# A change to a kernel

A Trainium2 kernel in Tile for eight cores. Each change is traced through the code before it is run; then its result is given, and at the end why.

## The inputs

From the reference program:

~~~python
kernel_name = 'mk_recurrent_d2_jaxref_r8_bce96d'
~~~

The reference program's inputs, by name, type and shape, before any split over the cores:

~~~text
L0_attn_x: bfloat16 [16, 256, 128]
L0_attn_w_qkv: bfloat16 [128, 384]
L0_attn_b_qkv: bfloat16 [384]
L0_attn_w_out: bfloat16 [128, 128]
L0_attn_b_out: bfloat16 [128]
L0_attn_w1_rpe: bfloat16 [1, 32]
L0_attn_b1_rpe: bfloat16 [32]
L0_attn_w2_rpe: bfloat16 [32, 16]
L0_attn_b2_rpe: bfloat16 [16]
L0_ffn_router_weight: bfloat16 [8, 128]
L0_ffn_router_bias: bfloat16 [8]
L0_ffn_gate_up_proj: bfloat16 [8, 128, 512]
L0_ffn_gate_up_bias: bfloat16 [8, 512]
L0_ffn_down_proj: bfloat16 [8, 256, 128]
L0_ffn_down_bias: bfloat16 [8, 128]
L1_attn_qk_w: bfloat16 [128, 256]
L1_attn_qk_b: bfloat16 [256]
L1_attn_v_w: bfloat16 [128, 128]
L1_attn_cproj_w: bfloat16 [128, 128]
L1_attn_resid_gain: bfloat16 [1, 16, 1, 1]
L1_attn_skip_gain: bfloat16 [1, 16, 1, 1]
L1_attn_centre_gain: bfloat16 [1, 16, 1, 1]
L1_ffn_W: bfloat16 [128, 128]
L1_ffn_b: bfloat16 [128]
L1_ffn_V_r: bfloat16 [128, 32]
L1_ffn_C: bfloat16 [128, 32]
~~~

## The kernel

This version passes the check below.

~~~python
import math
import numpy as np
import ml_dtypes
import concourse.bass as bass
from concourse import mybir
A = mybir.ActivationFunctionType
ALU = mybir.AluOpType
AX = mybir.AxisListType
BF = mybir.dt.bfloat16
F32 = mybir.dt.float32
F16 = mybir.dt.float16
F32R = mybir.dt.float32r
PSUM = bass.MemoryType.PSUM
BIG = 3.0e38
RT8 = math.sqrt(8.0)
SB2SB = True
NWARM = 11
def input_shard_spec():
    return {"L0_attn_x": (("core_a", "core_b", "hbm"), None, None)}
def _consts():
    d = 255.0 - np.arange(512, dtype=np.float64)
    rel = np.sign(d) * np.log1p(np.abs(d))
    relc = np.broadcast_to(rel.astype(np.float32), (32, 512)).copy()
    ident = np.eye(128, dtype=np.float32)
    i = np.arange(128)
    u = np.arange(224) - 96
    m_qk = np.where(u[None, :] > (i % 32)[:, None], BIG, 0.0).astype(np.float32)
    cb = np.concatenate([ident, m_qk], axis=1).astype(ml_dtypes.bfloat16)
    k = np.arange(256)
    ut = np.where(k[:, None] <= k[None, :], -1.0 / (k[None, :] + 1.0), 0.0)
    ut = ut.reshape(2, 128, 256).transpose(1, 0, 2).reshape(128, 512).astype(np.float16)
    ones_pad = np.zeros((128, 160), np.float16)
    for g in range(4):
        ones_pad[:, 40 * g:40 * g + 8] = 1.0
    ch = np.concatenate([ut, ones_pad], axis=1)
    rep = (i % 32) // 8
    msk = np.stack([np.where(rep == 1, -1.0, 0.0), np.where(rep == 2, -1.0, 0.0)], axis=1)
    iota8 = np.broadcast_to(np.arange(8, dtype=np.float32), (128, 8))
    eps = np.full((128, 1), 1e-5)
    gm = (((i % 32) // 8)[:, None] == np.arange(4)[None, :]).astype(np.float64) / -RT8
    cf = np.concatenate([ident, msk, iota8, eps, gm], axis=1).astype(np.float32)
    return relc, cb, ch, cf
def kernel(tc, ins, outs):
    nc = tc.nc
    out = outs[0]
    relc_n, cb_n, ch_n, cf_n = _consts()
    relc_d = nc.inline_tensor(relc_n, name="c_rel")
    cb_d = nc.inline_tensor(cb_n, name="c_bf")
    ch_d = nc.inline_tensor(ch_n, name="c_h")
    cf_d = nc.inline_tensor(cf_n, name="c_f")
    from contextlib import ExitStack
    ctx = ExitStack()
    W = ctx.enter_context(tc.tile_pool(name="wts", bufs=1))
    wk = ctx.enter_context(tc.tile_pool(name="work", bufs=3))
    dr = ctx.enter_context(tc.tile_pool(name="dram", bufs=1, space=bass.MemoryType.DRAM))
    pB = ctx.enter_context(tc.tile_pool(name="pB", bufs=8, space=PSUM))
    def T(shape, dt, name):
        return W.tile(shape, dt, name=name)
    def bank():
        return pB.tile([128, 512], F32, name="B")
    mm = nc.tensor.matmul
    tr = nc.tensor.transpose
    V = nc.vector
    S = nc.scalar
    G = nc.gpsimd
    ld = nc.sync.dma_start
    x = T([128, 2, 2, 128], BF, "x")
    rp = T([33, 18], BF, "rp")
    relc = T([32, 512], F32, "relc")
    cf = T([128, 143], F32, "cf")
    idf = cf[:, 0:128]
    nmq, nmk = cf[:, 128:129], cf[:, 129:130]
    iota8 = cf[:, 130:138]
    eps = cf[:, 138:139]
    gm = cf[:, 139:143]
    wqkv = T([128, 384], BF, "wqkv")
    rows = T([128, 1024], BF, "rows")
    cb = T([128, 352], BF, "cb")
    idb = cb[:, 0:128]
    m_qk = cb[:, 128:352]
    rw = T([8, 128], BF, "rw")
    gub = T([8, 512], BF, "gub")
    dnb = T([8, 128], BF, "dnb")
    gup = T([128, 8, 512], BF, "gup")
    dwn = T([128, 8, 2, 128], BF, "dwn")
    wo = T([128, 128], BF, "wo")
    qkw = T([128, 256], BF, "qkw")
    vw = T([128, 128], BF, "vw")
    cw = T([128, 128], BF, "cw")
    fw = T([128, 128], BF, "fw")
    vc = T([128, 64], BF, "vc")
    gains = T([128, 3, 16], BF, "gains")
    qkb = T([128, 2], BF, "qkb")
    qkbf = T([128, 6], F32, "qkbf")
    idh = T([128, 128], F16, "idh")
    ch = T([128, 672], F16, "ch")
    onesp = ch[:, 512:672]
    V.memset(rows[:].bitcast(F32), 0.0)
    def row(lo, n, nm):
        ld(out=rows[0:1, lo:lo + n], in_=ins[nm].rearrange("(o j) -> o j", o=1))
    ld(out=x[:], in_=ins["L0_attn_x"].rearrange("b (p c) d -> p b c d", c=2))
    ld(out=rp[0:32, 0:1], in_=ins["L0_attn_w1_rpe"].rearrange("o j -> j o"))
    ld(out=rp[0:32, 1:2], in_=ins["L0_attn_b1_rpe"].rearrange("(j o) -> j o", o=1))
    ld(out=rp[0:32, 2:18], in_=ins["L0_attn_w2_rpe"][:, :])
    ld(out=rp[32:33, 2:18], in_=ins["L0_attn_b2_rpe"].rearrange("(o j) -> o j", o=1))
    nc.scalar.dma_start(out=relc[:], in_=relc_d[:, :])
    nc.scalar.dma_start(out=cf[:], in_=cf_d[:, :])
    nc.scalar.dma_start(out=wqkv[:], in_=ins["L0_attn_w_qkv"][:, :])
    row(0, 384, "L0_attn_b_qkv")
    ld(out=cb[:], in_=cb_d[:, :])
    ld(out=rw[:], in_=ins["L0_ffn_router_weight"][:, :])
    row(896, 8, "L0_ffn_router_bias")
    ld(out=gub[:], in_=ins["L0_ffn_gate_up_bias"][:, :])
    gsrc = ins["L0_ffn_gate_up_proj"].rearrange("e d n -> d e n")
    ld(out=gup[:, 0:2], in_=gsrc[:, 0:2])
    ld(out=gup[:, 2:8], in_=gsrc[:, 2:8])
    ld(out=dnb[:], in_=ins["L0_ffn_down_bias"][:, :])
    def late_loads():
        ld(out=dwn[:], in_=ins["L0_ffn_down_proj"].rearrange("e (p c) h -> p e c h", c=2))
        ld(out=ch[:], in_=ch_d[:, :])
        ld(out=wo[:], in_=ins["L0_attn_w_out"][:, :])
        row(384, 128, "L0_attn_b_out")
        row(512, 128, "L1_ffn_b")
        ld(out=qkb[:], in_=ins["L1_attn_qk_b"].rearrange("(c p) -> p c", p=128))
        ld(out=qkw[:], in_=ins["L1_attn_qk_w"][:, :])
        ld(out=vw[:], in_=ins["L1_attn_v_w"][:, :])
        ld(out=cw[:], in_=ins["L1_attn_cproj_w"][:, :])
        ld(out=fw[:], in_=ins["L1_ffn_W"][:, :])
        ld(out=vc[:, 0:32], in_=ins["L1_ffn_V_r"][:, :])
        ld(out=vc[:, 32:64], in_=ins["L1_ffn_C"][:, :])
        for gi, nm in enumerate(["resid", "skip", "centre"]):
            ld(out=gains[:, gi],
               in_=ins["L1_attn_%s_gain" % nm].rearrange("o h a b -> o (h a b)").broadcast_to([128, 16]))
    ones = T([128, 512], BF, "ones")
    G.memset(ones[:].bitcast(F32), float(np.array([0x3f803f80], np.uint32).view(np.float32)[0]))
    zeros = T([128, 128], BF, "zeros")
    G.memset(zeros[:], 0.0)
    def heat(banks, n):
        for bk in banks:
            mm(bk[:, 0:n], zeros[:], ones[:, 0:n], start=False, stop=False, skip_group_check=True)
    def preheat(bk, n):
        for _ in range(n):
            mm(bk[:, 256:512], zeros[:], ones[:, 0:256], start=True, stop=True, skip_group_check=True)
    hr = T([33, 512], F32, "hr")
    G.memset(hr[32:33, :], 1.0)
    wq_a = T([128, 4, 4, 4, 8], BF, "wqa")
    wk_a = T([128, 4, 4, 4, 8], BF, "wka")
    bq_a = T([128, 4, 4, 4, 8], BF, "bqa")
    bk_a = T([128, 4, 4, 4, 8], BF, "bka")
    for t in (wq_a, wk_a):
        V.memset(t[:].rearrange("d g r k i -> d (g r k i)").bitcast(F32), 0.0)
    for t in (bq_a, bk_a):
        G.memset(t[:].rearrange("d g r k i -> d (g r k i)").bitcast(F32), 0.0)
    mpad = T([128, 2, 4, 2, 4, 32], BF, "mpad")
    nm1 = T([128, 2, 3, 4, 4], F32, "nm1")
    Vp = T([128, 2, 2, 4, 160], F16, "Vp")
    Vp1 = T([128, 2, 2, 4, 160], F16, "Vp1")
    phase_a = ctx.enter_context(ExitStack())
    phase_a.enter_context(tc.manual_schedule(engines={mybir.EngineType.Activation}))
    S.preload_act_table_set("natural_log_exp_and_others")
    wps = bank()
    for _ in range(NWARM):
        mm(wps[:], ones[:, 0:128], ones[:], start=True, stop=True)
    def ln_stats(b, src, st, mv):
        for c in range(2):
            V.bn_stats(st[:, b, c], src[:, b, c])
            V.bn_aggr(mv[:, b, c], st[:, b, c])
    st0 = T([128, 2, 2, 6], F32, "st0")
    mv0 = T([128, 2, 2, 2], F32, "mv0")
    rs0 = T([128, 2, 2], F32, "rs0")
    xn = T([128, 2, 2, 128], F32, "xn")
    xh = T([128, 2, 256], F16, "xh")
    xl = T([128, 2, 256], F16, "xl")
    for b in range(2):
        ln_stats(b, x, st0, mv0)
    rpf = T([33, 18], F32, "rpf")
    V.tensor_copy(rpf[0:32, 0:2], rp[0:32, 0:2])
    V.tensor_scalar(rpf[:, 2:18], rp[:, 2:18], RT8, None, ALU.mult)
    S.activation(hr[0:32, :], relc[:], A.Relu, bias=rpf[0:32, 1:2], scale=rpf[0:32, 0:1])
    gps = bank()
    mm(gps[0:16, :], rpf[:, 2:18], hr[:], start=True, stop=True)
    S.activation(rs0[:], mv0[:, :, :, 1], A.Ln, bias=eps)
    S.activation(rs0[:], rs0[:], A.Exp, scale=-0.5)
    ghl = T([16, 2, 512], BF, "ghl")
    S.activation(ghl[:, 0], gps[0:16, :], A.Copy)
    V.tensor_tensor(ghl[:, 1], gps[0:16, :], ghl[:, 0], ALU.subtract)
    hank = []
    if SB2SB:
        for g in range(4):
            w = T([128, 992], BF, "hank%d" % g)
            s = ghl[g:g + 1]
            ps_ = s.ap[0][0]
            src = bass.AP(s.tensor, s.offset, [[4 * ps_, 4], [1, 32], [1, 992]])
            ld(out=w[:], in_=src)
            hank.append(w)
    else:
        gd = dr.tile([16, 2, 512], BF, name="gd")
        ld(out=gd[:], in_=ghl[:])
        for g in range(4):
            w = T([128, 992], BF, "hank%d" % g)
            base = gd[g]
            src = bass.AP(base.tensor, base.offset, [[4096, 4], [1, 32], [1, 992]])
            ld(out=w[:], in_=src)
            hank.append(w)
    late_loads()
    for b in range(2):
        tp = bank()
        for c in range(2):
            V.tensor_scalar(xn[:, b, c], x[:, b, c], mv0[:, b, c, 0:1], rs0[:, b, c:c + 1], ALU.subtract, ALU.mult)
            tr(tp[:, c * 128:(c + 1) * 128], xn[:, b, c], idf)
        src_v = tp[:, 0:256].rearrange("d (c p) -> d c p", c=2)
        hv = xh[:, b].rearrange("d (p c) -> d c p", c=2)
        S.activation(hv, src_v, A.Copy)
        V.tensor_tensor(xl[:, b].rearrange("d (p c) -> d c p", c=2), src_v, hv, ALU.subtract)
    xh2 = xh[:].rearrange("d b t -> d (b t)")
    xl2 = xl[:].rearrange("d b t -> d (b t)")
    for rep in range(3):
        V.tensor_copy(wq_a[:, :, :, rep, :], wqkv[:, 0:128].rearrange("d (r g i) -> d g r i", r=4, g=4))
        V.tensor_copy(wk_a[:, :, :, rep, :], wqkv[:, 128:256].rearrange("d (r g i) -> d g r i", r=4, g=4))
        G.tensor_copy(bq_a[0:1, :, :, rep, :], rows[0:1, 0:128].rearrange("d (r g i) -> d g r i", r=4, g=4))
        G.tensor_copy(bk_a[0:1, :, :, rep, :], rows[0:1, 128:256].rearrange("d (r g i) -> d g r i", r=4, g=4))
    G.memset(bk_a[0:1, :, :, 3, 0:1], -1.0)
    zero32 = lambda t: G.memset(t, 0.0)
    zero32(mpad[:].rearrange("p b g t r i -> p (b g t r i)").bitcast(F32))
    zero32(Vp[:].rearrange("p b k r i -> p (b k r i)").bitcast(F32))
    zero32(Vp1[:].rearrange("p b k r i -> p (b k r i)").bitcast(F32))
    dnb2 = T([8, 128], F16, "dnb2")
    rwT = T([128, 8], BF, "rwT")
    gb = T([128, 2, 2, 8], F32, "gb")
    lg = T([128, 4, 8], F32, "lg")
    t8 = T([128, 4, 8], F32, "t8")
    ix = T([128, 4, 8], mybir.dt.uint32, "ix")
    ixf = T([128, 4, 8], F32, "ixf")
    ex = T([128, 4, 8], F32, "ex")
    sm = T([128, 4], F32, "sm")
    mk = T([128, 4, 8], F32, "mk")
    cwt = T([128, 4, 8], F32, "cwt")
    cwT = T([8, 512], F16, "cwT")
    cwb = T([128, 8, 512], F16, "cwb")
    cwd = dr.tile([8, 512], F16, name="cwd")
    def router_logits():
        tps = bank()[:].bitcast(BF)
        tr(tps[:, 0:8], rw[:], idb[0:8, 0:8])
        for k, off in enumerate([0, 256]):
            for c in range(2):
                tr(tps[:, 8 + 16 * k + 8 * c:16 + 16 * k + 8 * c], gub[:, off + c:off + 256:2], idb[0:8, 0:8])
        V.tensor_copy(rwT[:], tps[:, 0:8])
        V.tensor_scalar(gb[:, 0], tps[:, 8:24].rearrange("p (c e) -> p c e", c=2), 1.702, None, ALU.mult)
        V.tensor_scalar(gb[:, 1], tps[:, 24:40].rearrange("p (c e) -> p c e", c=2), 1.0, None, ALU.add)
        lps = bank()
        for b in range(2):
            for c in range(2):
                o = lps[:, 16 * b + 8 * c:16 * b + 8 * c + 8]
                mm(o, xh[:, b, c:256:2], rwT[:], start=True, stop=False)
                mm(o, xl[:, b, c:256:2], rwT[:], start=False, stop=False)
                mm(o, ones[:, 0:128], rows[:, 896:904], start=False, stop=True)
        V.tensor_copy(lg[:], lps[:, 0:32].rearrange("p (t e) -> p t e", t=4))
        for t in range(4):
            V.max(t8[:, t], lg[:, t])
        V.tensor_tensor(ex[:], lg[:], t8[:, :, 0:1].broadcast_to([128, 4, 8]), ALU.subtract)
        S.activation(ex[:], ex[:], A.Exp)
        for t in range(4):
            V.max_index(ix[:, t], t8[:, t], lg[:, t])
        V.tensor_copy(ixf[:], ix[:])
        for t in range(4):
            V.tensor_scalar(mk[:, t], iota8, ixf[:, t, 0:1], None, ALU.is_equal)
            V.scalar_tensor_tensor(mk[:, t], iota8, ixf[:, t, 1:2], mk[:, t], ALU.is_equal, ALU.add)
        V.tensor_reduce(out=sm[:], in_=ex[:], axis=AX.X, op=ALU.add)
        V.reciprocal(sm[:], sm[:])
        V.tensor_tensor(cwt[:], ex[:], mk[:], ALU.mult)
        V.tensor_tensor(cwt[:], cwt[:], sm[:].unsqueeze(2).broadcast_to([128, 4, 8]), ALU.mult)
    def router_bc():
        ps = bank()
        for t in range(4):
            tr(ps[0:8, 128 * t:128 * t + 128], cwt[:, t], idf)
        cv = cwT[:].rearrange("e (b p c) -> e b c p", b=2, c=2)
        V.tensor_scalar(cv, ps[0:8, :].rearrange("e (b c p) -> e b c p", b=2, c=2), 1.0 / 1.702, None, ALU.mult)
        V.tensor_scalar(dnb2[:], dnb[:], 1.702, None, ALU.mult)
        ld(out=cwd[:], in_=cwT[:])
        ld(out=cwb[:], in_=bass.AP(cwd[:].tensor, cwd[:].offset, [[0, 128], [512, 8], [1, 512]]))
    Qa = [T([128, 2, 256], F32R, "qa%d" % g) for g in range(4)]
    Ka = [T([128, 2, 256], F32R, "ka%d" % g) for g in range(4)]
    def proj(g):
        for which in range(2):
            wa, ba = (wq_a, bq_a) if which == 0 else (wk_a, bk_a)
            ps = bank()
            lw = wa[:, g].rearrange("d r k i -> d (r k i)")
            lb = ba[:, g].rearrange("d r k i -> d (r k i)")
            rev = slice(None, None, -1) if which == 0 else slice(None)
            mm(ps[:], lw, xh[:, :, rev], start=True, stop=False)
            mm(ps[:], lw, xl[:, :, rev], start=False, stop=False)
            mm(ps[:], lb, ones[:], start=False, stop=True)
            hi = wk.tile([128, 512], F32R, name="qkhi", bufs=2)
            S.activation(hi[:], ps[:], A.Copy)
            dst = (Qa if which == 0 else Ka)[g]
            V.scalar_tensor_tensor(dst[:].rearrange("p b t -> p (b t)"), hi[:].bitcast(F32), nmq if which == 0 else nmk, ps[:], ALU.mult, ALU.add)
    def vproj():
        for b in range(2):
            ps = bank()
            for kt in range(2):
                o = ps[:, 128 * kt:128 * kt + 128]
                mm(o, xh[:, b, 128 * kt:128 * kt + 128], wqkv[:, 256:384], start=True, stop=False)
                mm(o, ones[:, 0:128], rows[:, 256:384], start=False, stop=True)
            for kt in range(2):
                V.tensor_copy(
                    Vp[:, b, kt].rearrange("p r (g i) -> p r g i", g=4)[:, :, :, 0:8],
                    ps[:, 128 * kt:128 * kt + 128].rearrange("p (r g i) -> p r g i", r=4, g=4))
    def id32(r):
        return idb[32 * r:32 * r + 32, 32 * r:32 * r + 32]
    ALL = ((0, 1, 2, 3),)
    HALF = ALL
    def bias_mm(banks, g, rs):
        for a in range(2):
            for j in range(4):
                for r in rs:
                    w = hank[g][32 * r:32 * r + 32, 512 * a + 32 * j:512 * a + 32 * j + 384]
                    src = bass.AP(w.tensor, w.offset, [list(w.ap[0]), [128, 2], [1, 256]])
                    mm(banks[r][32 * j:32 * j + 32, :].rearrange("p (k t) -> p k t", k=2), id32(r), src,
                       start=False, stop=(a == 1), skip_group_check=True)
    def mask_mm(banks, mt):
        for j in range(4):
            for r in range(4):
                ps = banks[r][32 * j:32 * j + 32, 0:384]
                dst = bass.AP(ps.tensor, ps.offset, [list(ps.ap[0]), [256, 2], [1, 128]])
                src = mt[32 * r:32 * r + 32, 96 - 32 * j:224 - 32 * j].unsqueeze(1).broadcast_to([32, 2, 128])
                mm(dst, id32(r), src, start=False, stop=True, skip_group_check=True)
    bk = {}
    def p1_l0(b, g, parts=HALF):
        banks = [bank() for _ in range(4)]
        q, k = Qa[g], Ka[g]
        for rs in parts:
            for qt in range(2):
                for r in rs:
                    p0 = 32 * r
                    mm(banks[r][:, 256 * qt:256 * qt + 256], q[p0:p0 + 32, b, 128 * qt:128 * qt + 128], k[p0:p0 + 32, b, :],
                       start=(qt == 0), stop=False, skip_group_check=True)
            bias_mm(banks, g, rs)
            if b == 0 and g == 3:
                heat([banks[r] for r in rs], 512)
        bk[b, g] = banks
    def rd_l0(b, g):
        banks = bk[b, g]
        for r in range(4):
            V.tensor_reduce(out=mpad[:, b, g, :, r, 24], in_=banks[r][:].rearrange("p (t k) -> p t k", t=2), axis=AX.X, op=ALU.max)
    def pass1_l0(b, g):
        p1_l0(b, g, ALL)
        rd_l0(b, g)
    mts = {}
    def m_rows(key, mp, b, g2):
        ps = bank()[:].bitcast(BF)
        for i in range(2):
            for qt in range(2):
                tr(ps[:, 256 * i + 128 * qt:256 * i + 128 * qt + 128], mp[:, b, g2 + i, qt].rearrange("p r i -> p (r i)"), idb)
        for i in range(2):
            V.tensor_tensor(Qa[g2 + i][:, b], Qa[g2 + i][:, b].bitcast(F32), ps[:, 256 * i:256 * i + 256], ALU.add)
    pts = {}
    def qk2_l0(b, g, hot=0):
        banks = [bank() for _ in range(4)]
        q, k = Qa[g], Ka[g]
        for rs in HALF:
            for kt in range(2):
                for r in rs:
                    p0 = 32 * r
                    mm(banks[r][:, 256 * kt:256 * kt + 256], k[p0:p0 + 32, b, 128 * kt:128 * kt + 128], q[p0:p0 + 32, b, :],
                       start=(kt == 0), stop=False, skip_group_check=True)
                    if hot and kt == 0 and r < 3:
                        heat([banks[r]] * (1, 1, 3)[r], 256)
            bias_mm(banks, g, rs)
        bk["q", b, g] = banks
    def ep(key, lo=0, hi=4):
        for r in range(lo, hi):
            if r % 2 == 0:
                pt = wk.tile([128, 1024], F16, name="pt", bufs=12)
            h = pt[:, 512 * (r % 2):512 * (r % 2) + 512]
            S.activation(h, bk[key][r][:], A.Exp, scale=1.0 / RT8)
            pts.setdefault(key, []).append(h)
    def pv_l0(b, g, O):
        tiles = pts["q", b, g]
        for kt in range(2):
            for r in range(4):
                st = (g == 0 and kt == 0)
                rhs = tiles[r][:, 256 * kt:256 * kt + 256]
                mm(O[32 * r:32 * r + 32, 0:256], Vp[:, b, kt, r, 32 * g:32 * g + 32], rhs, start=st,
                   stop=(g == 3 and kt == 1), skip_group_check=True)
            for r in range(4):
                rhs = tiles[r][:, 256 * kt:256 * kt + 256]
                mm(O[32 * r:32 * r + 32, 256:512], onesp[:, 32 * g:32 * g + 32], rhs, start=False,
                   stop=(g == 3 and kt == 1), skip_group_check=True)
    OT = T([128, 2, 256], F16, "OT")
    def recip(O):
        rc = wk.tile([128, 256], F32, name="rc", bufs=2)
        S.activation(rc[:], O[:, 256:512], A.Ln)
        S.activation(rc[:], rc[:], A.Exp, scale=-1.0)
        return rc
    def rcp(O):
        return recip(O)
    def ot0(b, O, rc):
        V.tensor_tensor(OT[:, b, ::-1], O[:, 0:256], rc[:], ALU.mult)
    act = T([128, 8, 2, 512], F16, "act")
    gg = T([128, 2, 2, 128], F32, "gg")
    z7 = 7.0 * 1.702
    glu7 = z7 / (1.0 + math.exp(-z7))
    gls, ubs = {}, {}
    def moe_up(e):
        gl = wk.tile([128, 2, 512], F16, name="gl", bufs=6)
        ub = wk.tile([128, 2, 512], F16, name="ub", bufs=6)
        for c in range(2):
            ps = bank()
            mm(ps[:], gup[:, e, c:256:2], xh2, start=True, stop=True)
            S.activation(gl[:, c], ps[:], A.Silu, bias=gb[:, 0, c, e:e + 1], scale=1.702)
        for c in range(2):
            ps = bank()
            mm(ps[:], gup[:, e, 256 + c:512:2], xh2, start=True, stop=True)
            S.activation(ub[:, c], ps[:], A.Identity, bias=gb[:, 1, c, e:e + 1])
        gls[e], ubs[e] = gl, ub
    def moe_weight(e):
        gl, ub = gls[e], ubs[e]
        V.tensor_scalar(gl[:], gl[:], glu7, None, ALU.min)
        V.tensor_scalar(ub[:], ub[:], -6.0, 8.0, ALU.max, ALU.min)
        (G if e in (1, 3) else V).tensor_tensor(gl[:], gl[:], cwb[:, e].unsqueeze(1).broadcast_to([128, 2, 512]), ALU.mult)
        (G if e < 7 else V).tensor_tensor(act[:, e], ub[:], gl[:], ALU.mult)
    def sig_exp(sg):
        S.activation(sg, sg, A.Exp, scale=-1.0)
        S.activation(sg, sg, A.Ln, bias=1.0)
        S.activation(sg, sg, A.Exp, scale=-1.0)
    sg0 = [T([128, 256], F32, "sg0_%d" % b) for b in range(2)]
    Y = {}
    def moe_down(b, h):
        if h == 0:
            Y[b] = bank()
        ps = Y[b]
        if h == 0:
            for c in range(2):
                o = ps[:, 128 * c:128 * c + 128]
                mm(o, cwT[:, 256 * b + c:256 * b + 256:2], dnb2[:], start=(c == 0), stop=False, skip_group_check=True)
        for e in range(4 * h, 4 * h + 4):
            for c in range(2):
                o = ps[:, 128 * c:128 * c + 128]
                for ci in range(2):
                    mm(o, act[:, e, ci, 256 * b + c:256 * b + 256:2], dwn[:, e, ci], start=False,
                       stop=(e == 7 and ci == 1), skip_group_check=True)
    def moe_y(b):
        V.tensor_copy(gg[:, b].rearrange("p c d -> p (c d)"), Y[b][:, 0:256])
        V.tensor_scalar(sg0[b][:], gg[:, b].rearrange("p c d -> p (c d)"), -44.0, None, ALU.max)
    def gate_mul(b):
        f = gg[:, b].rearrange("p c d -> p (c d)")
        V.tensor_tensor(f, f, sg0[b][:], ALU.mult)
    x1 = T([128, 2, 2, 128], F32, "x1")
    def resid_pe(b, n=0):
        ps = bank()
        preheat(ps, n)
        for c in range(2):
            o = ps[:, 128 * c:128 * c + 128]
            mm(o, OT[:, b, c:256:2], wo[:], start=True, stop=False)
            mm(o, ones[:, 0:128], rows[:, 384:512], start=False, stop=True)
        return ps
    def resid_v(b, ps):
        t = wk.tile([128, 2, 128], F32, name="r0")
        V.tensor_tensor(t[:], gg[:, b], ps[:, 0:256].rearrange("p (c d) -> p c d", c=2), ALU.mult)
        V.tensor_tensor(x1[:, b], t[:], x[:, b], ALU.add)
        ln_stats(b, x1, st1, mv1)
    vct = T([32, 256], BF, "vct")
    vsk = T([128, 2, 128], F16, "vsk")
    weff = T([128, 128], BF, "weff")
    def l1_weights():
        V.tensor_copy(qkbf[:, 0:2], qkb[:])
        V.tensor_scalar(qkbf[:, 2:6], gm, qkbf[:, 1:2], None, ALU.mult)
        G.tensor_copy(idh[:], idf)
        vct_ps = bank()[:].bitcast(BF)
        tr(vct_ps[0:32, 0:128], vc[:, 0:32], idb)
        tr(vct_ps[0:32, 128:256], vc[:, 32:64], idb)
        V.tensor_copy(vct[:], vct_ps[0:32, 0:256])
        we_ps = bank()
        mm(we_ps[:, 0:128], fw[:], idb, start=True, stop=False)
        mm(we_ps[:, 0:128], vct[:, 0:128], vct[:, 128:256], start=False, stop=True)
        for i in range(2):
            G.tensor_tensor(vsk[:, i].rearrange("p (h i) -> p h i", i=8), vw[:].rearrange("p (h i) -> p h i", i=8),
                            gains[:, 1 + i].unsqueeze(2).broadcast_to([128, 16, 8]), ALU.mult)
        V.tensor_copy(weff[:], we_ps[:, 0:128])
    zh = T([128, 2, 256], F16, "zh")
    QK1 = [T([128, 5, 256], F32R, "qk1_%d" % b) for b in range(2)]
    Vs1 = T([128, 2, 2, 128], F16, "Vs1")
    g1 = T([128, 2, 2, 128], F32, "g1")
    st1 = T([128, 2, 2, 6], F32, "st1")
    mv1 = T([128, 2, 2, 2], F32, "mv1")
    rs1 = T([128, 2, 2], F32, "rs1")
    zn = T([128, 2, 2, 128], F16, "zn")
    def rs_a(b):
        S.activation(rs1[:, b], mv1[:, b, :, 1], A.Ln, bias=eps)
        S.activation(rs1[:, b], rs1[:, b], A.Exp, scale=-0.5)
    def zn_v(b):
        for c in range(2):
            V.tensor_scalar(zn[:, b, c], x1[:, b, c], mv1[:, b, c, 0:1], rs1[:, b, c:c + 1], ALU.subtract, ALU.mult)
    def zt_pe(b, n=0):
        tp = bank()
        preheat(tp, n)
        tp = tp[:].bitcast(F16)
        for c in range(2):
            tr(tp[:, c * 128:(c + 1) * 128], zn[:, b, c], idh[:])
        return tp
    def zh_v(b, tp):
        V.tensor_copy(zh[:, b].rearrange("d (p c) -> d c p", c=2), tp[:, 0:256].rearrange("d (c p) -> d c p", c=2))
    def qk1_pe(b, two=False, n=0):
        ps = bank()
        if two:
            pa = bank()
            for _ in range(n):
                mm(pa[:, 0:256], zeros[:], ones[:, 0:256], start=True, stop=True, skip_group_check=True)
        mm(ps[:, 0:256], qkw[:, 0:128], zh[:, b], start=True, stop=True)
        mm(ps[:, 256:512], qkw[:, 128:256], zh[:, b], start=True, stop=True)
        if not two:
            return ps
        mm(pa[:, 256:512], qkw[:, 128:256], zh[:, b], start=True, stop=True)
        return ps, pa
    def qk1_v(b, ps, i):
        if i == 0:
            V.tensor_scalar(QK1[b][:, 0], ps[:, 0:256], qkbf[:, 0:1], None, ALU.add)
        else:
            V.tensor_scalar(QK1[b][:, i], ps[:, 256:512], qkbf[:, 1:2], gm[:, i - 1:i], ALU.add, ALU.mult)
    def qk1_a(b, ps, i):
        if i == 0:
            S.activation(QK1[b][:, 0], ps[:, 0:256], A.Identity, bias=qkbf[:, 0:1])
        else:
            S.activation(QK1[b][:, i], ps[:, 256:512], A.Identity, bias=qkbf[:, 1 + i:2 + i], scale=gm[:, i - 1:i])
    def v_pe(b):
        ps = bank()
        for kt in range(2):
            zk = zh[:, b, 128 * kt:128 * kt + 128]
            mm(ps[:, 128 * kt:128 * kt + 128], zk, vw[:], start=True, stop=True)
            mm(ps[:, 256 + 128 * kt:384 + 128 * kt], zk, vsk[:, 1], start=True, stop=True)
        return ps
    def v_v(b, ps):
        for kt in range(2):
            V.tensor_tensor(
                Vp1[:, b, kt].rearrange("p r (g i) -> p r g i", g=4)[:, :, :, 0:8],
                ps[:, 128 * kt:128 * kt + 128].rearrange("p (r g i) -> p r g i", r=4, g=4),
                gains[:, 0].rearrange("p (r g) -> p r g", r=4).unsqueeze(3).broadcast_to([128, 4, 4, 8]), ALU.mult)
        S.activation(Vs1[:, b].rearrange("p k d -> p (k d)"), ps[:, 256:512], A.Copy)
    sk = T([128, 2, 256], F16, "sk")
    def skip_pe(b):
        ps = bank()
        mm(ps[:, 0:256], Vs1[:, b, 0], ch[:, 0:256], start=True, stop=False)
        mm(ps[:, 0:256], Vs1[:, b, 1], ch[:, 256:512], start=False, stop=False)
        mm(ps[:, 0:256], vsk[:, 0], zh[:, b], start=False, stop=True)
        return ps
    def skip_a(b, ps):
        S.activation(sk[:, b], ps[:, 0:256], A.Copy)
    sg1 = T([128, 512], F32, "sg1")
    g1f = g1[:].rearrange("p b c d -> p (b c d)")
    def gate_pe():
        ps = bank()
        for b in range(2):
            for c in range(2):
                o = ps[:, 256 * b + 128 * c:256 * b + 128 * c + 128]
                mm(o, zh[:, b, c:256:2], weff[:], start=True, stop=False)
                mm(o, ones[:, 0:128], rows[:, 512:640], start=False, stop=True)
        return ps
    def gate_v(ps):
        S.activation(g1f, ps[:], A.Copy)
    def gate_max():
        V.tensor_scalar(sg1[:], g1f, -44.0, None, ALU.max)
    def diag(bk, j, u):
        v = bk[32 * j:32 * j + 32, :]
        if u == 0:
            return v.rearrange("p (n t) -> p n t", t=128)
        return v.rearrange("p (n k t) -> p n k t", k=2, t=128)[:, :, 1]
    def mask_l1(banks, mt, u, rs):
        for j in range(4):
            for r in rs:
                src = mt[32 * r:32 * r + 32, 96 - 32 * j:224 - 32 * j].unsqueeze(1).broadcast_to([32, 4 if u == 0 else 2, 128])
                mm(diag(banks[r], j, u), id32(r), src, start=False, stop=True, skip_group_check=True)
    def p1_l1(b, u, rs):
        banks = {r: bank() for r in rs}
        q, k = QK1[b][:, 0], QK1[b]
        for r in rs:
            p0 = 32 * r
            if u == 0:
                mm(banks[r][:].rearrange("p (g t) -> p g t", g=4), q[p0:p0 + 32, 0:128], k[p0:p0 + 32, 1:5, 0:128],
                   start=True, stop=False, skip_group_check=True)
            else:
                mm(banks[r][:].rearrange("p (g t) -> p g t", g=2), q[p0:p0 + 32, 128:256], k[p0:p0 + 32, 2 * u - 1:2 * u + 1, :],
                   start=True, stop=False, skip_group_check=True)
        mask_l1(banks, m_qk, u, rs)
        bk.setdefault((1, b, u), {}).update(banks)
    def rd_l1(b, u, lo=0, hi=4):
        banks = bk[1, b, u]
        n = 4 if u == 0 else 2
        for r in range(lo, hi):
            V.tensor_reduce(out=nm1[:, b, u, r, 0:n], in_=banks[r][:].rearrange("p (g t) -> p g t", g=n), axis=AX.X, op=ALU.min)
    Pq = {}
    def ep1(b, u, lo=0, hi=4):
        banks = bk[1, b, u]
        n = 4 if u == 0 else 2
        w = 512 // n
        for r in range(lo, hi):
            p = wk.tile([128, 512], F16, name="pq", bufs=8)
            for i in range(n):
                S.activation(p[:, w * i:w * i + w], banks[r][:, w * i:w * i + w], A.Exp, scale=-1.0, bias=nm1[:, b, u, r, i:i + 1])
            Pq[b, u, r] = p
    def tp1(b, u, h, n=0):
        ps = bank()
        preheat(ps, n)
        ps = ps[:].bitcast(F16)
        for i in range(2):
            for k in range(4):
                c = 512 * i + 128 * k
                tr(ps[:, c:c + 128], Pq[b, u, 2 * h + i][:, 128 * k:128 * k + 128], idh[:])
        return ps
    def cp1(b, u, h, ps, eng):
        pt = wk.tile([128, 1024], F16, name="pt", bufs=12)
        if eng == 0:
            V.tensor_copy(pt[:], ps)
        else:
            S.activation(pt[:], ps, A.Copy)
        pts.setdefault(("q1", b, u), []).extend([pt[:, 0:512], pt[:, 512:1024]])
    def pv_l1(b, u, O):
        tiles = pts["q1", b, u]
        q0 = 0 if u == 0 else 128
        for n in range(4):
            g, kt = (n, 0) if u == 0 else (2 * u - 2 + n // 2, n % 2)
            for r in range(4):
                rhs = tiles[r][:, 128 * n:128 * n + 128]
                mm(O[32 * r:32 * r + 32, q0:q0 + 128], Vp1[:, b, kt, r, 32 * g:32 * g + 32], rhs, start=(u == 0 and n == 0),
                   stop=False, skip_group_check=True)
            for r in range(4):
                rhs = tiles[r][:, 128 * n:128 * n + 128]
                mm(O[32 * r:32 * r + 32, 256 + q0:384 + q0], onesp[:, 32 * g:32 * g + 32], rhs, start=False,
                   stop=(u == 2 and n == 3), skip_group_check=True)
    x2 = T([128, 2, 256], BF, "x2")
    every = [T([128, 8, 256], BF, "every%d" % b) for b in range(2)]
    def o1_v(b, O, rc):
        o1 = wk.tile([128, 256], F16, name="o1", bufs=2)
        V.tensor_tensor(o1[:], O[:, 0:256], rc[:], ALU.mult)
        return o1
    def out0(b):
        ps = bank()
        for c in range(2):
            mm(ps[:, 128 * c:128 * c + 128], sk[:, b, c:256:2], cw[:], start=(c == 0), stop=False, skip_group_check=True)
        return ps
    def out1(b, ps, o1):
        for c in range(2):
            mm(ps[:, 128 * c:128 * c + 128], o1[:, c:256:2], cw[:], start=False, stop=(c == 1), skip_group_check=True)
    def fin_v(b, ps):
        t = wk.tile([128, 256], F32, name="fin", bufs=2)
        V.tensor_tensor(t[:], ps[:, 0:256], g1[:, b].rearrange("p c d -> p (c d)"), ALU.mult)
        V.tensor_tensor(x2[:, b], t[:], x1[:, b].rearrange("p c d -> p (c d)"), ALU.add)
    def gather(b):
        with tc.collective(replica_groups=[list(range(8))], shared_outs=[every[b][:]], sems=1) as cc:
            (recv,) = cc.sems
            cc.remote_dma_broadcast_einops(every[b][:], x2[:, b], remote_sem=recv, repeat="R p f -> S p R f")
            cc.wait_inc(recv, 16, acquire=[every[b][:]])
        ld(out=out[b:16:2].rearrange("r (p c) d -> p r (c d)", c=2), in_=every[b][:])
    proj(0)
    router_logits()
    S.preload_act_table_set("silu_and_others")
    pass1_l0(0, 0)
    proj(1)
    moe_up(0)
    router_bc()
    moe_up(1)
    pass1_l0(0, 1)
    proj(2)
    moe_up(2)
    moe_weight(0)
    moe_up(3)
    pass1_l0(0, 2)
    proj(3)
    moe_up(4)
    moe_weight(1)
    moe_weight(2)
    moe_up(5)
    pass1_l0(0, 3)
    m_rows(0, mpad, 0, 0)
    moe_weight(3)
    moe_weight(4)
    moe_up(6)
    vproj()
    m_rows(0, mpad, 0, 2)
    moe_up(7)
    pre = S.preload_act_table_set("natural_log_exp_and_others")
    phase_a.close()
    ctx.enter_context(tc.issue_after(pre.ins))
    l1_weights()
    ET = mybir.EngineType
    ctx.enter_context(tc.manual_schedule(engines={ET.PE, ET.DVE, ET.Activation}))
    Q0 = lambda b, g: ("q", b, g)
    Q1 = lambda b, u: ("q1", b, u)
    qk2_l0(0, 0)
    p1_l0(1, 0)
    ep(Q0(0, 0))
    rd_l0(1, 0)
    qk2_l0(0, 1, 2)
    moe_weight(5)
    ep(Q0(0, 1))
    p1_l0(1, 1)
    rd_l0(1, 1)
    moe_weight(6)
    qk2_l0(0, 2)
    ep(Q0(0, 2))
    p1_l0(1, 2)
    rd_l0(1, 2)
    qk2_l0(0, 3)
    m_rows(0, mpad, 1, 0)
    moe_weight(7)
    ep(Q0(0, 3))
    p1_l0(1, 3)
    rd_l0(1, 3)
    qk2_l0(1, 0)
    ep(Q0(1, 0))
    O0 = bank()
    pv_l0(0, 0, O0)
    pv_l0(0, 1, O0)
    moe_down(0, 0)
    m_rows(0, mpad, 1, 2)
    qk2_l0(1, 1)
    moe_down(0, 1)
    moe_y(0)
    pv_l0(0, 2, O0)
    pv_l0(0, 3, O0)
    ep(Q0(1, 1))
    sig_exp(sg0[0][:])
    rc = rcp(O0)
    gate_mul(0)
    ot0(0, O0, rc)
    qk2_l0(1, 2)
    rps = resid_pe(0)
    O1 = bank()
    pv_l0(1, 0, O1)
    resid_v(0, rps)
    ep(Q0(1, 2))
    qk2_l0(1, 3)
    moe_down(1, 0)
    rs_a(0)
    zn_v(0)
    tp = zt_pe(0)
    zh_v(0, tp)
    pv_l0(1, 1, O1)
    kps, kpa = qk1_pe(0, True)
    ep(Q0(1, 3))
    qk1_v(0, kps, 0)
    qk1_v(0, kps, 1)
    qk1_v(0, kps, 2)
    qk1_a(0, kpa, 3)
    qk1_a(0, kpa, 4)
    moe_down(1, 1)
    moe_y(1)
    pv_l0(1, 2, O1)
    H = [(b, u, h) for b in range(2) for u in range(3) for h in range(2)]
    def p(k):
        b, u, h = H[k]
        p1_l1(b, u, (2 * h, 2 * h + 1))
    def R(k):
        b, u, h = H[k]
        rd_l1(b, u, 2 * h, 2 * h + 2)
    def E(k):
        b, u, h = H[k]
        ep1(b, u, 2 * h, 2 * h + 2)
    Tb = {}
    def Tr(k, n=0):
        Tb[k] = tp1(*H[k], n)
    def C(k, eng=None):
        cp1(*H[k], Tb[k], k % 2 if eng is None else eng)
    p(0)
    pv_l0(1, 3, O1)
    sig_exp(sg0[1][:])
    rc = rcp(O1)
    R(0)
    gate_mul(1)
    ot0(1, O1, rc)
    p(1)
    rps = resid_pe(1)
    E(0)
    R(1)
    resid_v(1, rps)
    p(2)
    rs_a(1)
    E(1)
    R(2)
    zn_v(1)
    Tr(0)
    tp = zt_pe(1, 2)
    zh_v(1, tp)
    C(0)
    kps, kpa = qk1_pe(1, True, 0)
    E(2)
    qk1_v(1, kps, 0)
    qk1_v(1, kps, 1)
    Tr(1)
    p(3)
    R(3)
    qk1_a(1, kpa, 2)
    C(1)
    qk1_a(1, kpa, 3)
    qk1_a(1, kpa, 4)
    for k in range(3, 12):
        if k < 11:
            p(k + 1)
        Tr(k - 1)
        E(k)
        if k < 11:
            R(k + 1)
        C(k - 1)
        if k == 4:
            vps0 = v_pe(0)
            v_v(0, vps0)
        if k == 5:
            vps1 = v_pe(1)
            v_v(1, vps1)
        if k == 6:
            gps1 = gate_pe()
            gate_v(gps1)
            gate_max()
        if k == 7:
            O0 = bank()
            pv_l1(0, 0, O0)
            sig_exp(sg1[:])
        if k == 8:
            pv_l1(0, 1, O0)
        if k == 9:
            pv_l1(0, 2, O0)
            rc = rcp(O0)
            V.tensor_tensor(g1f, g1f, sg1[:], ALU.mult)
            o1 = o1_v(0, O0, rc)
            sps0 = skip_pe(0)
            V.tensor_copy(sk[:, 0], sps0[:, 0:256])
        if k == 10:
            ops = out0(0)
            out1(0, ops, o1)
            fin_v(0, ops)
            gather(0)
            sps1 = skip_pe(1)
            V.tensor_copy(sk[:, 1], sps1[:, 0:256])
            O1 = bank()
            pv_l1(1, 0, O1)
    Tr(11)
    pv_l1(1, 1, O1)
    C(11, 0)
    ops = out0(1)
    pv_l1(1, 2, O1)
    rc = rcp(O1)
    o1 = o1_v(1, O1, rc)
    out1(1, ops, o1)
    fin_v(1, ops)
    gather(1)
    ctx.close()
~~~

## The check

Each version is built for the chip and then run in the instruction-level simulator with its race detector on. The run must end, and the outputs must be finite and agree with the reference within bounds. A version can fail by a data race, a semaphore race, a deadlock, NaN or inf, wrong values, a read of memory that it has not written, or a refusal by the build. The simulator fills memory that was never written with NaN and refuses most reads of bytes that still belong to an earlier tile. Tile gives a tile its slot at its first write; tiles of one tag take their slots in the order in which the code first writes them, while other ready work may be reordered; a deadlock over slots is found when the kernel is built.

## Change 1, to the kernel above

~~~diff
--- before.py
+++ after.py
@@ -152,7 +152,8 @@
     for t in (bq_a, bk_a):
         G.memset(t[:].rearrange("d g r k i -> d (g r k i)").bitcast(F32), 0.0)
     mpad = T([128, 2, 4, 2, 4, 32], BF, "mpad")
-    nm1 = T([128, 2, 3, 4, 4], F32, "nm1")
+    nm1 = T([128, 2, 3, 4, 4], F32R, "nm1")
+    idr = T([128, 128], F32R, "idr")
     Vp = T([128, 2, 2, 4, 160], F16, "Vp")
     Vp1 = T([128, 2, 2, 4, 160], F16, "Vp1")
     phase_a = ctx.enter_context(ExitStack())
@@ -466,6 +467,7 @@
         V.tensor_copy(qkbf[:, 0:2], qkb[:])
         V.tensor_scalar(qkbf[:, 2:6], gm, qkbf[:, 1:2], None, ALU.mult)
         G.tensor_copy(idh[:], idf)
+        G.tensor_copy(idr[:], idf)
         vct_ps = bank()[:].bitcast(BF)
         tr(vct_ps[0:32, 0:128], vc[:, 0:32], idb)
         tr(vct_ps[0:32, 128:256], vc[:, 32:64], idb)
@@ -587,15 +589,17 @@
         n = 4 if u == 0 else 2
         for r in range(lo, hi):
             V.tensor_reduce(out=nm1[:, b, u, r, 0:n], in_=banks[r][:].rearrange("p (g t) -> p g t", g=n), axis=AX.X, op=ALU.min)
+    def nm_pe(b, u, lo, hi):
+        n = 4 if u == 0 else 2
+        for r in range(lo, hi):
+            mm(bk[1, b, u][r][:].rearrange("p (g t) -> p g t", g=n), idr[:], nm1[:, b, u, r, 0:n].unsqueeze(2).broadcast_to([128, n, 512 // n]),
+               start=False, stop=True, skip_group_check=True)
     Pq = {}
     def ep1(b, u, lo=0, hi=4):
         banks = bk[1, b, u]
-        n = 4 if u == 0 else 2
-        w = 512 // n
         for r in range(lo, hi):
             p = wk.tile([128, 512], F16, name="pq", bufs=8)
-            for i in range(n):
-                S.activation(p[:, w * i:w * i + w], banks[r][:, w * i:w * i + w], A.Exp, scale=-1.0, bias=nm1[:, b, u, r, i:i + 1])
+            S.activation(p[:], banks[r][:], A.Exp, scale=-1.0)
             Pq[b, u, r] = p
     def tp1(b, u, h, n=0):
         ps = bank()
@@ -755,6 +759,9 @@
     def E(k):
         b, u, h = H[k]
         ep1(b, u, 2 * h, 2 * h + 2)
+    def N(k):
+        b, u, h = H[k]
+        nm_pe(b, u, 2 * h, 2 * h + 2)
     Tb = {}
     def Tr(k, n=0):
         Tb[k] = tp1(*H[k], n)
@@ -768,33 +775,37 @@
     gate_mul(1)
     ot0(1, O1, rc)
     p(1)
+    N(0)
     rps = resid_pe(1)
     E(0)
     R(1)
+    p(2)
+    N(1)
     resid_v(1, rps)
-    p(2)
     rs_a(1)
     E(1)
+    Tr(0)
     R(2)
     zn_v(1)
-    Tr(0)
     tp = zt_pe(1, 2)
     zh_v(1, tp)
     C(0)
+    N(2)
     kps, kpa = qk1_pe(1, True, 0)
     E(2)
     qk1_v(1, kps, 0)
     qk1_v(1, kps, 1)
-    Tr(1)
     p(3)
     R(3)
     qk1_a(1, kpa, 2)
+    Tr(1)
     C(1)
     qk1_a(1, kpa, 3)
     qk1_a(1, kpa, 4)
     for k in range(3, 12):
         if k < 11:
             p(k + 1)
+        N(k)
         Tr(k - 1)
         E(k)
         if k < 11:
~~~

### Trace

1. Hunks in order.
   - `nm1` becomes F32R, same shape; a new `idr` [128,128] F32R adds 512 B per partition.
   - `l1_weights` gains `G.tensor_copy(idr[:], idf)`.
   - New `nm_pe(b, u, lo, hi)`: one matmul per r into the existing score bank `bk[1, b, u][r]`, with stationary `idr` and moving `nm1` broadcast over keys.
   - `ep1` drops its per-chunk loop and its `bias=`; there is one Exp per bank.
   - New `N(k)`. `N(0)`, `N(1)`, `N(2)` and `N(k)` enter the tail; `p(2)` moves ahead of `resid_v(1, rps)`, `Tr(0)` ahead of `R(2)`, `Tr(1)` behind `p(3)`.

2. Legality of the new operands. `idr` is written on GPSIMD, SBUF to SBUF, from `idf = cf[:, 0:128]`, which a DMA loads. `nm1` is written by the Vector engine into SBUF as F32R, with a min, not a sum. Both matmul operands are F32R, K=128, M=128. For u=0 the shape is [128,4,128] and for u=1,2 it is [128,2,256]; both are 512 fp32 = 2048 B, one bank. `QK1` is F32R on the same engine as well. Growth of 512 B is small.

3. Are all values read by `nm_pe` written? `rd_l1` writes `nm1[:, b, u, r, 0:n]` with n=4 for u=0 and n=2 otherwise. `nm_pe` reads the same `0:n`. The unwritten `2:4` of u=1,2 is never read. `idr` is complete before the first matmul through its tracked dependency.

4. Does the matmul add, or overwrite? `p1_l1` starts each bank with `start=True` over 128 partitions and 512 columns. The Trainium skill's PSUM page states that a matmul without `first_mm` adds where the written bit is set. `nm_pe` uses `start=False`, and nothing else starts a group in that bank in between, so it adds to every element.

5. Data order. `N(k)` reads what `R(k)` wrote and writes a bank that `R(k)` reads; `E(k)` reads the bank afterwards. These are ordinary tile dependencies, which are turned into semaphores. Bank sharing between the Tensor and Vector or Scalar engines is serialised by the same tracking.

6. Could the in-order queues deadlock? First trips, PE: p(0), pv, p(1), N(0), resid_pe, p(2), N(1), Tr(0), zt_pe, N(2), qk1_pe, p(3), Tr(1). DVE: R(0), gate_mul, ot0, R(1), resid_v, R(2), zn_v, zh_v, C(0), qk1_v, R(3). ACT: sig_exp, recip, E(0), rs_a, E(1), E(2), qk1_a(2), C(1), qk1_a(3), qk1_a(4).
   - N(0) needs R(0), which needs only p(0). N(1) needs R(1), which stands ahead of `resid_v`.
   - Through p(2), live banks are at most O1, two of p(0), two of p(1), rps, two of p(2): eight.
   - Tr(0) needs a ninth; O1 frees after `ot0` and p(0)'s pair after E(0), none of which waits for Tr(0) or anything after it on PE.
   - zt_pe waits zn_v, then rs_a(1), then resid_v, all ahead of it. N(2) needs R(2), ahead of zn_v.
   - qk1_pe's two banks can take those of p(1), free after E(1).
   - p(3) can take tp's and Tr(0)'s banks, free after zh_v and C(0).

7. Loop trips. At k=3: p(4), N(3), Tr(2), E(3), R(4), C(2). R(3) was issued before the loop. At k=7: p(8), N(7), Tr(6); R(7) was issued at trip 6. At k=11: no p; N(11) uses R(11) from trip 10. p(k+1) needs slots that E(k-1) frees, and N(k-1) preceded it on PE. No cycle appears.

8. Arithmetic of the exponent. `qk1_v` forms the keys as `(ps + b) * gm`, with `gm` built by `/ -RT8`. So bank = -s, where s is the scaled score. The mask adds `BIG`, so masked elements are large and positive, and `scale=-1.0` sends them to 0. `rd_l1` takes `ALU.min`, so nm1 = -max(s). The old line gave exp(-bank + nm1) = exp(s - max).

9. The new bank is bank + I·nm1 = -s - max, because `ident = np.eye(128)` is positive and the copy to `idr` does not negate. `S.activation(p[:], banks[r][:], A.Exp, scale=-1.0)` then gives exp(s + max). The old bias was added after the scale by -1; the new term is added before it, so its sign is flipped.

10. Does the normalisation cancel this? The shift is constant along one query row of one head: u=0 covers keys 0:128 for queries 0:128, and u=1,2 cover all 256 keys for queries 128:256. `pv_l1` sums the same tiles through `onesp`, so in exact arithmetic the ratio is unchanged. The question becomes one of range.

11. Range. `p` is F16, finite up to 65504, so exponents above about 11.09 overflow. The largest element of a row is now exp(2·max) instead of exp(0) = 1. Any row with max above about 5.5 yields inf. A row whose max is below about -8.7 rounds wholly to zero; then `recip` takes Ln of 0, and the product is 0·inf. Row 0 has one allowed key, so a negative max is easy there.

12. What inf does: `tp1` transposes p through the PE against `idh`, and `pv_l1` multiplies it by V entries, zero padding of `Vp1` and zeros of `onesp`. inf·0 is NaN. The sum becomes inf or NaN, and the output follows.

13. Size of the scores: the drawn inputs are not printed. The kernel treats magnitudes as large: q and k of layer 0 are carried as hi and lo parts, the gate is clamped at `-44.0` before exp, and F32R is used for `QK1`. With eight-wide heads over 8192 (row, head) pairs per core, even unit-variance q and k can reach a max above 5.5. Only small weights would keep every row inside the range.

14. Weighing. Order, slots, coverage and operand rules close. The sign in steps 8 and 9 is certain; its harm depends on the range, and the range is very probably exceeded. The first sign would be inf in `pq`, then NaN. A pass stays possible if the layer 1 scores are small, since the shift then cancels. The forecast is NaN or inf.

Verdict before the run: it produces NaN or inf (chance of passing: 12 in 100).

### Result

The version produced NaN or inf.

~~~text
concourse.bass_interp.WorkerFailure: Worker process crashed during simulation: 1 (exit code 1), 2 (exit code 1), 3 (exit code 1), 4 (exit code 1), 5 (exit code 1), 6 (exit code 1), 7 (exit code 1), 8 (exit code 1)
Worker 1 raised bass_rust.NonfiniteError: dt.float32@B_1637_set:[[512, 128], [1, 512]]_acted has 31237 nonfinite elements, 47.66387939453125%
(The other workers' errors are in this exception's `raised`, and on stderr.)
~~~

## Trying a fix

Step 9 found it: `nm_pe` adds `nm1` before `scale=-1.0`. The tile `B_1637` is likely a layer 1 score bank at `ep1`; 31237 of 65536 elements are nonfinite, near the 33024 unmasked ones of a `u == 0` bank. Negating `idr` restores the sign for every `nm_pe` call.

~~~diff
--- before.py
+++ after.py
@@ -468,5 +468,5 @@
         V.tensor_scalar(qkbf[:, 2:6], gm, qkbf[:, 1:2], None, ALU.mult)
         G.tensor_copy(idh[:], idf)
-        G.tensor_copy(idr[:], idf)
+        V.tensor_scalar(idr[:], idf, -1.0, None, ALU.mult)
         vct_ps = bank()[:].bitcast(BF)
         tr(vct_ps[0:32, 0:128], vc[:, 0:32], idb)
~~~

The bank becomes bank - nm1, so the Exp gives exp(s - max), at most about 1, and masked elements still go to 0. Rounding of `nm1` shifts a whole row and cancels in the ratio. No space is added; one 128-column Vector write replaces the GPSIMD copy, ahead of the manual schedule. The build already accepted the slots. A race or value fault in the reordered tail could still show. Chance of passing: 88 in 100.

The patched version passed the check.

The pass confirms that a negated `idr` cures the fault, and the reordered tail ran clean with it; the patched version was not run on a chip. It adds no order beyond the tracked dependency on `idr` and undoes nothing of the change, except that this one write moves from GPSIMD to the Vector engine. It does not confirm that the named bank was a layer 1 score bank of `u == 0`; that reading stays likely.

## Why change 1 failed

The rule is the code's own arithmetic, and the Trainium skill's page on ScalarE states it as func(scale * in + bias). A bias is added after the scale, so folding it into the input ahead of a scale of -1 needs its negative. Before the change `bias=nm1` stood behind the scale and kept every exponent at or below 0.

On a chip (not run) the same sum would be formed and the exponentials would overflow, so a chip run is harmed, not only the checker.

The trace in hindsight. Steps 8 and 9 decided it. Recounted: 11.09, 5.5, -8.7, 8192 pairs, the eight live banks and the loop trips all hold. Step 13 rested on a guess about score size, since the drawn inputs are not printed; the result bears out its expectation on worker 1, where the range was exceeded. The other seven workers crashed too, but their errors are not printed.

Step 14 expected the first inf in `pq`, while the message names float32 values of a tile `B` with the suffix `_acted`, likely the Exp's result before it is stored in `pq`. If the first Exp raised it, the run stopped before any transpose of `pq`, so the NaN of step 12 was never reached. The all-zero rows of step 11 are the same sign fault: in the patched version each row's largest exponent is 0, up to rounding, so both ends vanish.

To carry over. When an activation's bias is folded into its input ahead of a scale, check that the folded term is the bias divided by that scale, so its negative for a scale of -1; a shift that softmax would cancel exactly can still overflow if its sign is wrong.
